# A change to a kernel

A Trainium2 kernel in raw Bass. Each change is traced through the code before it is run; then its result is given, and at the end why.

## The inputs

From the reference program:

~~~python
kernel_name = 'mk_flamingo_gated_d1_seqx_r2_4460f4'
~~~

The reference program's inputs, by name, type and shape:

~~~text
x: float32 [4, 1024, 512]
ctx_1024: float32 [4, 1024, 512]
g_xattn: float32 [1]
g_ffn: float32 [1]
L0_ffn_w_gate: float32 [1536, 512]
L0_ffn_w_up: float32 [1536, 512]
L0_ffn_w_down: float32 [512, 1536]
~~~

## The kernel

This version passes the check below. Parts that the changes do not touch are left out, as marked.

~~~python
from contextlib import ExitStack
import concourse.bass as bass
import numpy as np
from concourse import mybir
ALU = mybir.AluOpType
ACT = mybir.ActivationFunctionType
AX = mybir.AxisListType
F32 = mybir.dt.float32
F16 = mybir.dt.float16
I16 = mybir.dt.int16
U16 = mybir.dt.uint16
B, T, H, NH, HD, I = 4, 1024, 512, 16, 32, 1536
# ... lines 13 to 19 left out
SCALE = float(np.float32(1.0) / np.sqrt(np.float32(HD)))
# ... lines 21 to 81 left out
class Step:
    def __init__(self, g):
# ... lines 84 to 92 left out
        self.high = self.low = self.key_bias = None
        if -1 <= p and p + 2 < NQ:
            if w == 8:
                self.key_bias = p + 2
            elif w in (9, 12):
                self.high = (p + 2, 1, w // 12)
            elif w in ((10, 14) if p >= 0 else (14, 15)):
# ... lines 100 to 106 left out
        self.rope = None
        if 0 <= p and p + 2 < NQ and w in (0, 2, 6, 8, 10, 14):
            k = (0, 2, 6, 8, 10, 14).index(w)
            self.rope = (p + 2, 1 - k // 3, k % 3)
        elif -10 <= g <= -5:
            self.rope = (1, 1 - (g + 10) // 3, (g + 10) % 3)
        self.add = hf - 1 if s == 5 and 1 <= hf < NHALF else None
# ... lines 114 to 119 left out
        self.load_context = p + 3 if w == 1 and 0 <= p and p + 3 < NQ else None
        self.load_columns = p + 3 if w == 6 and 0 <= p and p + 3 < NQ else None
        self.stack = {0: (1, 0), 1: (1, 1), 2: (0, 0), 9: (0, 1)}.get(w) if 0 <= p and p + 1 < NQ else None
        self.rows = self.hm if 0 <= self.hm < NHALF and self.im == 7 else None
# ... lines 124 to 130 left out
        elif s in (1, 2) and 1 <= hf < NHALF:
            self.dens = (hf - 1, s)
        elif last and s in (3, 5, 7):
            self.dens = (hf, s // 2 - 1)
        elif hf == NHALF and s == 1:
            self.dens = (hf - 1, 3)
        self.num_out = hf - 1 if s == 1 and 1 <= hf <= NHALF else None
        self.den_out = hf - 1 if s == (2 if hf == NHALF else 3) and 1 <= hf <= NHALF else None
        self.stats = None
        if w >= 14 and 0 <= p < NQ:
            self.stats = (p, 0, w - 14)
        elif w == 0 and 1 <= p <= NQ:
            self.stats = (p - 1, 0, 2)
        elif p == NQ and 5 <= w < 8:
            self.stats = (p - 1, 1, w - 5)
        elif 6 <= w < 9 and 1 <= p < NQ:
# ... lines 147 to 152 stand in the diff
    for jobs in (layer_norm_jobs(), gate_weight_jobs()):
        for st in steps:
            st.side += jobs.get(st.g, [])
    for i, st in enumerate(steps):
        if 8 * st.qc + st.s == 8 and 1 <= st.p <= NQ and st.p % 4 == 0:
            if st.p < NQ:
                steps[i + 1].aggregate = st.p // 4 - 1
    for b, p in enumerate(DEVIATION_GROUPS):
        for st in steps:
            if st.g == 16 * p + 12:
                st.deviation = b
    return steps
STEPS = all_steps()
TILE_JOBS = other_weight_jobs()
def x_tile(u, lag):
# ... lines 168 to 171 left out
    for st in STEPS:
# ... lines 173 to 176 left out
        if st.low is not None:
            uses.append(("part", *st.low))
    return uses
UNIT_USES = unit_uses()
UNIT = {use: n for n, use in enumerate(UNIT_USES)}
def part_no(p, w, half):
    return 4 * p + 2 * (1 - w) + half + 1
def stack_no(p):
    return 16 * p + 16
def score_no(hf, kt, h):
    return 32 * hf + 4 * kt + h + 1
def max_no(hm, u):
    return 16 * hm + u + 1
def den_no(hf, n):
    return 3 * hf + n + 1
# ... lines 192 to 198 stand in the diff
    return 12 * m + k + 1
def wsc_no(m, n):
    return n if m == 0 else 4 + 6 * (m - 1) + n
ALL_ORDER = ("w0", "x_row", "w1", "w2", "g_row", "s_row", "h_row", "u_row", "o_row")
BY_TENSOR = ("x_row", "u_row", "o_row")
ALL_NO = {}
for name in ALL_ORDER:
    ALL_NO[name] = max(ALL_NO.values(), default=0) + (2 if name in BY_TENSOR else 9)
R1, R2 = 10, 9
class Arena:
    def __init__(self, nc):
        self.nc, self.at, self.end = nc, (nc.sbuf_base + 63) // 64 * 64, nc.sbuf_usable_end // 64 * 64
    def __call__(self, name, shape, dt):
        size = int(np.prod(shape[1:])) * {F32: 4, F16: 2, I16: 2, U16: 2}[dt]
        t = self.nc.alloc_sbuf_tensor_at(name, shape, dt, offset=self.at)
# ... lines 214 to 216 left out
class Kernel:
    def __init__(self, nc, ctx, x, ctx_in, gx, gf, wg, wu, wd, cos_d, sin_d, id_d, bias_d, out):
        self.nc = nc
        self.gx, self.gf, self.w_in = gx, gf, (wg, wu, wd)
        self.cos_d, self.sin_d, self.id_d, self.bias_d = cos_d, sin_d, id_d, bias_d
# ... lines 222 to 229 left out
        self.wt_d = [[nc.dram_tensor(f"wt{m}{j}_scratch", shape, F16).ap() for j in range(2)]
                     for m, shape in enumerate(((I, H), (I, H), (H, I)))]
        self.quad = quad = [ctx.enter_context(nc.psum_tensor(f"quad{i}", [128, 1024], F32)) for i in range(4)]
        self.score = [quad[2][:, 0:512], quad[2][:, 512:1024]]
        self.num, self.den = quad[3][:, 0:512], quad[3][:, 512:1024]
        A = Arena(nc)
        self.ident = A("ident", [128, 128], F32)
        self.gg = A("gg", [128, 2], F32)
        self.tg = A("tg", [128, 2], F32)
        small = A("small", [128, 5, 8], F32)
        self.half, self.eps, self.one_half, self.minus, self.twice = (small[:, i, :] for i in range(5))
# ... lines 241 to 260 left out
        self.cos = A("cos", [128, 8, HD], F32)
        self.sin = A("sin", [128, 8, HD], F32)
        self.ones = A("ones", [128, HD], F32)
# ... lines 264 to 266 left out
        self.cg = [A(f"cg{i}", [128, 8, 128], F32) for i in range(3)]
        self.QA = [A(f"QA{i}", [128, 8, 4, 128], F16) for i in range(2)]
        self.KA = [A(f"KA{i}", [128, 8, 4, 128], F16) for i in range(2)]
        self.Pb = [A(f"P{i}", [128, 4, 512], F32) for i in range(NP - 1)]
        self.bias = nc.alloc_sbuf_tensor_at("bias", [32, T], F32, offset=A.at - 2 * 8192)
        self.biasT = A("biasT", [128, 8, 4, 16], F16)
# ... lines 273 to 291 left out
        A.at = x_and_w
# ... lines 293 to 297 left out
        self.xn = A("xn", [128, 8, 128], F32)
        self.t1 = [A(f"t1{i}", [128, 8, 128], F32) for i in range(2)]
        self.t2 = A("t2", [128, 8, 128], F32)
        self.S = [A(f"S{i}", [128, 8, 4, 4, HD], F16) for i in range(2)]
        self.cg.append(A("cg3", [128, 8, 128], F32))
# ... lines 303 to 306 left out
        A.at = early
# ... lines 308 to 310 left out
        A.at = start
# ... lines 312 to 321 left out
        A.at = gt_at
        self.Wd = [A(f"Wd{i}", [128, OT, H], F16) for i in range(2)]
        assert A.at <= gq_at
        A.at = start
# ... lines 326 to 332 left out
        A.at = x2s_at
# ... lines 334 to 337 left out
        def sem(name):
            return ctx.enter_context(nc.semaphore(name))
        self.d_id, self.d_g, self.d_cs, self.d_bias = sem("d_id"), sem("d_g"), sem("d_cs"), sem("d_bias")
        self.d_cg = [sem(f"d_cg{i}") for i in range(4)]
        self.d_xg = [sem(f"d_xg{i}") for i in range(4)]
        self.d_xl = [sem(f"d_xl{i}") for i in range(NXL)]
        self.d_st = [[sem(f"d_st{i}{j}") for j in range(2)] for i in range(2)]
# ... lines 345 to 359 left out
        self.pe_bias, self.pe_max = sem("pe_bias"), sem("pe_max")
# ... lines 361 to 363 left out
        self.a_tg, self.a_bias = sem("a_tg"), sem("a_bias")
        self.a_xn, self.a_hi, self.a_exp = sem("a_xn"), sem("a_hi"), sem("a_exp")
        self.a_num, self.a_den, self.a_wh = sem("a_num"), sem("a_den"), sem("a_wh")
        self.a_wn, self.a_wi = sem("a_wn"), sem("a_wi")
        self.a_xhi, self.a_ev, self.a_gq = sem("a_xhi"), sem("a_ev"), sem("a_gq")
        self.a_sig, self.a_top, self.a_uabs = sem("a_sig"), sem("a_top"), sem("a_uabs")
        self.a_pab, self.a_uq, self.a_oh = sem("a_pab"), sem("a_uq"), sem("a_oh")
        self.v_aux, self.v_bias, self.v_st1, self.v_mv1 = sem("v_aux"), sem("v_bias"), sem("v_st1"), sem("v_mv1")
        self.v_rope0, self.v_lo, self.v_max, self.v_cm, self.v_row = sem("v_rope0"), sem("v_lo"), sem("v_max"), sem("v_cm"), sem("v_row")
        self.v_rec, self.v_x2, self.v_x2b = sem("v_rec"), sem("v_x2"), sem("v_x2b")
        self.v_sum, self.v_st2, self.v_mv2, self.v_ymax = sem("v_sum"), sem("v_st2"), sem("v_mv2"), sem("v_ymax")
        self.v_wmax, self.v_wsc, self.v_wmul, self.v_wrnd = sem("v_wmax"), sem("v_wsc"), sem("v_wmul"), sem("v_wrnd")
        self.v_wl, self.v_xc, self.v_xq, self.v_xlo = sem("v_wl"), sem("v_xc"), sem("v_xq"), sem("v_xlo")
        self.v_mx, self.v_sgq, self.v_top, self.v_gmax = sem("v_mx"), sem("v_sgq"), sem("v_top"), sem("v_gmax")
        self.v_g2, self.v_q, self.v_pab, self.v_pmax = sem("v_g2"), sem("v_q"), sem("v_pab"), sem("v_pmax")
        self.v_oq, self.v_ol, self.v_out, self.v_all = sem("v_oq"), sem("v_ol"), sem("v_out"), sem("v_all")
# ... lines 380 to 385 stand in the diff
    def bank(self, use, half):
        return self.quad[UNIT[use] % 2][:, 512 * half:512 * half + 512]
    def bank_release(self, use, half):
        n = UNIT[use] - 2
        while n >= 0:
            kind, *a = UNIT_USES[n]
            if kind == "max":
                return self.v_max, max_no(*a)
            if kind == "out":
                return (self.v_x2 if half else self.v_rec), a[0] + 1
            if half == 0:
# ... lines 397 to 402 stand in the diff
        if m == 0:
            return k % 3, k // 3, (0, k - 3) if k >= 3 else None
        n = 24 * (m - 1) + k
        old = ((n - 4) // 24 + 1, (n - 4) % 24) if n >= 4 else (0, 21 + n) if n < 3 else None
        return n % 4, n // 4 + (8 if n % 4 < 3 else 0), old
    def w_tile(self, m, k):
        if m < 2:
            return self.w_in[m][128 * k:128 * k + 128, :]
        return self.w_in[2][128 * (k // 3):128 * (k // 3) + 128, 512 * (k % 3):512 * (k % 3) + 512]
    def x_row_buffer(self, n):
        if n < 8:
            return self.xl[n % NXL], self.d_xl[n % NXL], 16 * (n // NXL) + 16
        return self.xl2[n % 2], self.d_xl2[n % 2], 16 * ((n - 8) // 2) + 16
    def scalar(self, k):
        return self.qs[:, k:k + 1]
def columns(p):
    return p // 4, slice(128 * (p % 4), 128 * (p % 4) + 128)
# ... lines 420 to 431 left out
        until = 48 * step // 25 if step <= 25 else 48 + (48 - LATE) * min(step - 25, 21) // 21
# ... lines 433 to 449 left out
def sync_program(e, K):
    def load_context(p):
        b, c = columns(p)
        if p >= 4:
            e.wait_ge(K.pe_pv, 16 * (p - 4) + 16)
        e.dma_start(K.cg[(p + 1) % 4][:, :, :], K.cr[b, :, :, c]).then_inc(K.d_cg[(p + 1) % 4], 16)
# ... lines 456 to 460 left out
    def load_rows(n):
        if n == 7:
            e.wait_ge(K.v_st1, 1)
        elif n >= 10:
            e.wait_ge(K.v_st1, n - 1)
        tile, sem, _ = K.x_row_buffer(n)
        e.dma_start(tile[:, :], K.x_rows[128 * n:128 * n + 128, :]).then_inc(sem, 16)
    def load_stack(p, w, half):
        if p >= 2:
            e.wait_ge(K.pe_score, score_no(2 * (p - 2) + 1, 7, 3))
        if w:
            e.wait_ge(K.a_kb, p + 1)
        if p == 0 and half == 0:
            e.wait_ge(K.v_aux, 2)
        if p > 0 and (w, half) == (0, 1):
# ... lines 476 to 484 stand in the diff
        row = K.QA[p % 2][100:101, 4 * qc:4 * qc + 4, :, :].rearrange("o i h q -> o (i h) q")
        e.dma_start(row, K.crow[k][0:16, :]).then_inc(K.d_crow[k], 16)
    def load_weight(m, k):
        z, use, old = K.w_buffer(m, k)
        if (m, k) == (0, 0):
            e.wait_ge(K.v_st1, 8)
        if (m, k) == (1, 3):
            e.wait_ge(K.v_st2, 12 * NQ)
        if old is not None:
            m0, k0 = old
            if k0 < 12:
                e.wait_ge(K.v_wmax, w_no(m0, k0))
            else:
                e.wait_ge(K.g_wq, w_no(m0, k0 - 12))
        e.dma_start(K.wl[z][:, :], K.w_tile(m, k % 12)).then_inc(K.d_wl[z], 16)
    def store_weight(m, n):
        for i in range(2):
            src = K.wh[n % 2][i][:, :]
            if m < 2:
                dst = K.wt_d[m][i][128 * n:128 * n + 128, :]
            else:
                dst = K.wt_d[m][i][128 * (n // 3):128 * (n // 3) + 128, 512 * (n % 3):512 * (n % 3) + 512]
            if i == 0:
                e.wait_ge(K.a_wh, w_no(m, n))
            elif m == 0:
                e.wait_ge(K.g_wlo, w_no(m, n))
            else:
                e.wait_ge(K.v_wl, w_no(m - 1, n))
            e.dma_start(dst, src).then_inc(K.d_wh[n % 2][i], 16)
    def load_x(n):
        if n >= NXF:
            e.wait_ge(K.v_xlo, n - NXF + 1)
        if n % 8 == 0:
            e.wait_ge(K.d_x2s, 64 * (n // 8) + 64)
        e.dma_start(K.xf[n % NXF][:, :], K.x2_d[128 * n:128 * n + 128, :]).then_inc(K.d_xf[n % NXF], 16)
# ... lines 520 to 541 stand in the diff
        if st.load_context is not None:
            load_context(st.load_context)
        if st.stack is not None:
            load_stack(st.p + 1, *st.stack)
        if st.load_columns is not None:
            load_x_columns(st.load_columns)
        if st.rows is not None:
            write_rows(st.rows)
        if st.store is not None:
            p = st.store
            b, c = columns(p)
            if p == NQ - 1:
                e.wait_ge(K.v_x2b, 1)
            else:
                e.wait_ge(K.g_x2, 2 * p + 2)
            e.dma_start(K.x2r[b, :, :, c], K.x2s[:, :, :]).then_inc(K.d_x2s, 16)
        if st.ffn_loads:
# ... lines 559 to 561 left out
            for i in range(2):
                for j in range(2):
                    e.wait_ge(K.d_st[i][j], stack_no(NQ - 1))
# ... lines 565 to 617 left out
    def load_wd(part, j):
# ... lines 619 to 623 left out
        rows = slice(128 * j, 128 * j + 128)
        e.dma_start_transpose(K.Wd[part][:, :, rows], K.wt_d[2][part][rows, :]).then_inc(K.d_Wd, 16)
# ... lines 626 to 647 left out
    def load_product(n):
        load_up(n // 4, slice(GW * (n % 4), GW * (n % 4) + GW), GW)
    def load_o(n):
        ch, ot = TODO[n]
        load_up(ot, slice(512 * ch, 512 * ch + 512), 512)
# ... lines 653 to 687 left out
def tensor_program(e, K):
    ident = K.ident[:, :]
    def row_max(hm, u, c):
        p, qc, h, qt = hm // 2, hm % 2, u // 4, u % 4
        use = ("max", hm, u)
        if u == 0:
            if qc == 0:
                e.wait_ge(K.d_st[1][c], stack_no(p))
            if c == 0:
                e.wait_ge(K.d_st[0][qc], stack_no(p))
        if K.bank_release(use, c) and (c == 0 or K.bank_release(use, 1) != K.bank_release(use, 0)):
            e.wait_ge(*K.bank_release(use, c))
        mm = e.matmul(K.bank(use, c), K.QA[p % 2][0:100, 4 * qc + qt, h, :], K.KA[p % 2][0:100, 4 * c:4 * c + 4, h, :],
# ... lines 701 to 703 left out
    def score(hf, kt, h):
# ... lines 705 to 710 left out
        e.matmul(K.score[h % 2], K.KA[p % 2][0:101, kt, h, :],
                 K.QA[p % 2][0:101, 4 * qc:4 * qc + 4, h, :], start=True, stop=True).then_inc(K.pe_score, 1)
    e.wait_ge(K.d_id, 16)
    e.wait_ge(K.d_bias, 16)
    for i in range(8):
        mm = e.transpose(K.score[0][:, 32 * i:32 * i + 32], K.bias[:, 128 * i:128 * i + 128], ident[0:32, 0:32])
    mm.then_inc(K.pe_bias, 1)
# ... lines 718 to 730 left out
    before = None
    for st in STEPS:
        if st.inside:
            score(st.hf, st.s, 0)
            score(st.hf, st.s, 1)
# ... lines 736 to 739 left out
        if st.inside:
            score(st.hf, st.s, 2)
        if st.maxima:
            row_max(st.hm, 2 * st.im + 1, 1)
        if st.inside:
            score(st.hf, st.s, 3)
        if st.s == 1 and st.dens is not None:
            denominators(*st.dens)
        if before is not None and before.inside:
# ... lines 749 to 752 left out
            for h in range(4):
                mm = e.matmul(K.num[32 * h:32 * h + 32, :], K.cg[(p + 1) % 4][:, kt, 32 * h:32 * h + 32],
                              K.Pb[before.g % NP][:, h, :], start=kt == 0, stop=kt == 7)
            mm.then_inc(K.pe_pv, 1)
        if st.out is not None:
            hf = st.out
            for half, src, sem, done in ((0, K.denT, K.a_den, K.pe_tden), (1, K.numT, K.a_num, K.pe_tnum)):
# ... lines 760 to 762 left out
                for i in range(4):
                    mm = e.transpose(ps[:, 128 * i:128 * i + 128], src[:, 128 * i:128 * i + 128], ident)
# ... lines 765 to 767 left out
        before = st
# ... lines 769 to 781 left out
    def turn_column(name):
        e.wait_ge(K.v_all, ALL_NO[name] - 1)
        e.transpose(K.all_bank(name), K.column[:, :], ident).then_inc(K.pe_all, 1)
# ... lines 785 to 807 left out
    def down(ch, i, ot):
# ... lines 809 to 811 left out
        sl = slice(128 * i, 128 * i + 128)
# ... lines 813 to 819 left out
            mm.then_inc(K.pe_down, 1)
    for ot in range(OT):
        for i in range(4):
            down(0, i, ot)
    for ch in range(1, NCH):
        for i in range(4):
            for ot in range(OT):
                down(ch, i, ot)
def scalar_program(e, K):
    def normalize(p, first, last):
        b = p // 4
        for i in range(first, last):
            n = 8 * b + i
            if i == 0:
                e.wait_ge(K.d_xg[p % 4], 16 * (p // 4) + 16)
# ... lines 835 to 840 stand in the diff
                e.wait_ge(K.g_r1, r1_no(0))
            e.activation(K.xn[:, i, :], K.xg[p % 4][:, i, :], ACT.Identity, scale=K.rs1[:, n:n + 1], bias=K.nm1[:, n:n + 1]).then_inc(K.a_xn, 1)
    def key_bias(p):
        if p == 0:
            e.wait_ge(K.v_bias, 1)
            e.wait_ge(K.v_aux, 2)
        else:
            for half in range(2):
                e.wait_ge(K.d_st[1][half], stack_no(p - 1))
# ... lines 850 to 861 stand in the diff
        dst = dst[:, :, 0:3:2, :] if w else dst[:, :, 0:2, :]
        e.activation(dst, src, ACT.Copy).then_inc(K.a_hi, 1)
    def copy_part(p, w, half):
        use = ("part", p, w, half)
        e.wait_ge(K.g_rope, rope_no(p, w))
        e.wait_ge(*K.bank_release(use, 0))
        e.activation(K.bank(use, 0), K.t1[w][:, 4 * half:4 * half + 4, :].rearrange("t i c -> t (i c)"), ACT.Copy).then_inc(K.a_cp, 1)
    def exponent(hf, kt, h):
        pb = (8 * hf + kt) % NP
        n = 8 * hf + kt
        e.wait_ge(K.pe_score, score_no(hf, kt, h))
        if h == 0 and n >= NP:
            m = n - NP
            e.wait_ge(K.pe_pv, m + 1)
            hm, km = m // 8, m % 8
            if hm < NHALF - 1 and km % 3 < 2:
                e.wait_ge(K.g_sum, 3 * hm + km // 3 + 1)
            elif hm < NHALF - 1:
                e.wait_ge(K.d_acc[km // 3], 16 * hm + 16)
            else:
                e.wait_ge(K.v_sum, m // 2 - 4 * (NHALF - 1) + 1)
        e.activation(K.Pb[pb][:, h, :], K.score[h % 2], ACT.Exp, scale=SCALE / (QPOW * KPOW)).then_inc(K.a_exp, 1)
    def high_weight(m, n, src):
        e.wait_ge(K.g_wq, w_no(m, n))
# ... lines 886 to 900 stand in the diff
        if st.inside:
            exponent(st.hf, st.s, 0)
            exponent(st.hf, st.s, 1)
        if st.num_out is not None:
            hf = st.num_out
            e.wait_ge(K.pe_pv, 8 * hf + 8)
            if hf == 0:
                e.wait_ge(K.a_tg, 1)
            else:
                e.wait_ge(K.pe_tnum, hf)
            e.activation(K.numT[:, :], K.num, ACT.Copy, scale=K.tg[:, 0:1]).then_inc(K.a_num, 1)
        if st.den_out is not None:
            hf = st.den_out
            e.wait_ge(K.pe_den, den_no(hf, 3 if hf == NHALF - 1 else 2))
            if hf > 0:
                e.wait_ge(K.pe_tden, hf)
            e.activation(K.denT[:, :], K.den, ACT.Copy).then_inc(K.a_den, 1)
# ... lines 918 to 920 left out
        if st.key_bias is not None:
            key_bias(st.key_bias)
        if st.high is not None:
            high_part(*st.high)
        if st.low is not None:
            copy_part(*st.low)
        for job in st.side:
            if job[0] == "whigh":
                high_weight(*job[1:], K.wq[job[2] % NWQ][:, :])
            if job[0] == "wround":
# ... lines 931 to 934 left out
                e.activation(K.wi[:, :], K.wl[k % 3][:, :], ACT.Copy).then_inc(K.a_wi, 1)
            if job[0] == "wrounded":
                m, k = job[1:]
                e.wait_ge(K.a_wi, 2 * k + 1)
                e.activation(K.wl[k % 3][:, :], K.wi[:, :], ACT.Copy).then_inc(K.a_wi, 1)
            if job[0] == "wnorm_1":
                e.wait_ge(K.v_all, ALL_NO["w0"])
                e.activation(K.wmx[:, 2:3], K.wmx[:, 1:2], ACT.Copy, scale=1.0 / 256.0).then_inc(K.a_wn, 1)
            if job[0] == "wnorm_3":
                e.wait_ge(K.v_wsc, 4)
                e.activation(K.wsc[:, :], K.wsc[:, :], ACT.Copy, scale=K.wmx[:, 3:4]).then_inc(K.a_wn, 1)
        for p, i in st.norm:
            normalize(p, i, i + 1)
    def high_x(n):
# ... lines 949 to 951 left out
        e.activation(K.xs[n % NXS][:, 0:H], K.xf[n % NXF][:, :], ACT.Copy, bias=-MAGIC).then_inc(K.a_xhi, 1)
    def evict(k):
# ... lines 954 to 957 left out
        e.activation(K.ev[k % NEV][:, :], K.quad[k % 4][:, :], ACT.Copy).then_inc(K.a_ev, 1)
# ... lines 959 to 979 left out
    for ot in range(OT):
        for cp in range(4):
            evict(48 + 4 * ot + cp)
            for n in GATE_PLAN[4 * ot + cp]:
                if n < 48:
                    e.wait_ge(K.d_gt[n % NGT], 16 * (n // NGT) + 16)
                    e.activation(view(n), K.gt[n % NGT][:, :], ACT.Copy, scale=rg).then_inc(K.a_gq, 1)
                    e.wait_ge(K.a_gq, n + 1)
                    sigmoid(n, n)
                    if n == 1:
                        e.wait_ge(K.v_all, ALL_NO["s_row"])
                        e.activation(K.top[:, :], K.red[:, 11:12], ACT.Copy, scale=rg).then_inc(K.a_top, 1)
# ... lines 992 to 1019 left out
    def quantize_up(n):
# ... lines 1021 to 1026 left out
        e.activation(K.uq[n % NUQ][:, 0:512], K.uf[u % NUF][:, 0:512], ACT.Copy, scale=ru).then_inc(K.a_uq, 1)
    def high_o(n):
# ... lines 1029 to 1032 left out
        e.activation(K.oh[ch % 2][:, ot, :], K.oq[n % 2][:, :], ACT.Copy).then_inc(K.a_oh, 1)
# ... lines 1034 to 1038 left out
def vector_program(e, K):
    def row_stats(m):
        tile, sem, count = K.x_row_buffer(m)
        e.wait_ge(sem, count)
        e.bn_stats(K.st1[m % 2][:, :], tile[:, :]).then_inc(K.v_st1, 1)
        e.wait_ge(K.v_st1, m + 1)
        e.bn_aggr(K.mv1[:, m, :], K.st1[m % 2][:, :]).then_inc(K.v_mv1, 1)
# ... lines 1046 to 1061 left out
    def low_part(p, w, half):
        rows = slice(4 * half, 4 * half + 4)
        e.wait_ge(K.a_hi, part_no(p, w, half))
        if p > 0:
            e.wait_ge(K.d_st[w][half], stack_no(p - 1))
        dst = K.S[w][:, rows, :, :, :].rearrange("t i h n d -> t (i h) n d")
        src = K.t1[w][:, rows, :].rearrange("t i (h d) -> t (i h) d", d=HD)
        if p > 0:
            e.wait_ge(K.a_cp, part_no(p - 1, w, half))
            src = K.bank(("part", p, w, half), 0).rearrange("t (g d) -> t g d", d=HD)
        e.scalar_tensor_tensor(dst[:, :, 2 - w, :], src, 1.0, dst[:, :, 0, :], ALU.mult, ALU.subtract).then_inc(K.v_lo, 1)
    def centre_x(n):
        e.wait_ge(K.d_xf[n % NXF], 16 * (n // NXF) + 16)
        if n % 8 == 0:
            e.wait_ge(K.g_r2, R2 * (n // 8) + R2)
        e.tensor_scalar(K.xf[n % NXF][:, :], K.xf[n % NXF][:, :], K.mv2[:, n, 0:1], K.rs2[:, n:n + 1], ALU.subtract, ALU.mult).then_inc(K.v_xc, 1)
    for i in range(2):
        e.memset(K.cm[i][:, :], 0.0).then_inc(K.v_cm, 1)
    e.memset(K.S[0][:, :, :, 3, :], QPOW * KPOW).then_inc(K.v_aux, 1)
    e.memset(K.S[1][:, :, :, 3, :], -1.0).then_inc(K.v_aux, 1)
# ... lines 1082 to 1114 stand in the diff
            e.wait_ge(K.pe_all, BY_TENSOR.index(name) + 1)
            e.tensor_reduce(out, K.all_bank(name), AX.X, ALU.max).then_inc(K.v_all, 1)
            return
        n = ALL_NO[name] - 9
        e.tensor_reduce(K.spread[:, :], column.to_broadcast([128, 32]).unsqueeze(2), AX.X, ALU.max).then_inc(K.v_all, 1)
        e.wait_ge(K.v_all, n + 1)
        for i in range(4):
            e.transpose(K.turned[:, 32 * i:32 * i + 32], K.spread[32 * i:32 * i + 32, :]).then_inc(K.v_all, 1)
        e.wait_ge(K.v_all, n + 5)
        for i in range(4):
            e.tensor_reduce(out[32 * i:32 * i + 32, :], K.turned[:, :], AX.X, ALU.max).then_inc(K.v_all, 1)
    def weight_now(job):
        what, m = job[:2]
        wm = K.wmx
        if what == "wmax":
# ... lines 1130 to 1136 left out
        elif what == "wscale" and m > 0:
# ... lines 1138 to 1142 left out
        elif what == "wscale_r":
# ... lines 1144 to 1148 left out
        elif what == "wall":
            e.wait_ge(K.v_wsc, wsc_no(m, 3))
            everywhere(wm[:, 4 * m + 1:4 * m + 2], wm[:, 4 * m:4 * m + 1], f"w{m}")
        elif what == "wnorm_2":
            e.wait_ge(K.a_wn, 1)
            e.reciprocal(wm[:, 3:4], wm[:, 2:3]).then_inc(K.v_wsc, 1)
        elif what == "wnorm":
# ... lines 1156 to 1161 left out
    def low_weight(m, k, src):
# ... lines 1163 to 1166 left out
        e.tensor_tensor(K.wh[h][1][:, :], src, K.wh[h][0][:, :], ALU.subtract).then_inc(K.v_wl, 1)
    def round_weight(m, k):
        z, use, _ = K.w_buffer(m, 12 + k)
        blk = K.wl[z][:, :].rearrange("p (b e) -> p b e", e=32)
        rb = K.wrc[:, 16 * k:16 * k + 16].unsqueeze(2).to_broadcast([128, 16, 32])
        e.wait_ge(K.d_wl[z], 16 * use + 16)
        e.tensor_tensor(blk, blk, rb, ALU.mult).then_inc(K.v_wmul, 1)
        e.wait_ge(K.v_wmul, w_no(m - 1, k))
        e.tensor_scalar(K.wl[z][:, :], K.wl[z][:, :], MAGIC, MAGIC, ALU.add, ALU.subtract).then_inc(K.v_wrnd, 1)
    def aggregate(b):
        e.wait_ge(K.v_st2, stats_no(4 * b + 3))
        e.tensor_reduce(K.ya[b][0], K.rmx[:, :, :], AX.X, ALU.max).then_inc(K.v_mv2, 1)
        e.tensor_reduce(K.ya[b][1], K.rmn[:, :, :], AX.X, ALU.min).then_inc(K.v_mv2, 1)
        for i in range(4 if b == B - 1 else 0, 8):
            e.bn_aggr(K.mv2[:, 8 * b + i, :], K.st2[:, i, :, :].rearrange("p g s -> p (g s)")).then_inc(K.v_mv2, 1)
    def stats_no(p):
        return 12 * p + 12
    for st in STEPS:
# ... lines 1185 to 1190 stand in the diff
            y = K.x2s[:, 4 * qc:4 * qc + 4, :]
            den = K.bank(("out", hf), 0).rearrange("p (i c) -> p i c", c=128)
            num = K.bank(("out", hf), 1).rearrange("p (i h d) -> p i h d", i=4, d=HD)
            e.wait_ge(K.pe_tden, hf + 1)
            if hf > 0:
                e.wait_ge(K.v_x2, hf)
            e.reciprocal(K.rdn[:, :, :], den[:, :, 0::32]).then_inc(K.v_rec, 1)
            e.wait_ge(K.pe_tnum, hf + 1)
            e.wait_ge(K.v_rec, hf + 1)
            if p > 0 and qc == 0:
                e.wait_ge(K.d_x2s, 16 * p)
            e.tensor_tensor(y.rearrange("p i (h d) -> p i h d", d=HD), num, K.rdn[:, :, :].unsqueeze(3).to_broadcast([128, 4, 4, HD]),
                            ALU.mult).then_inc(K.v_x2, 1)
            if hf == NHALF - 1:
                e.wait_ge(K.v_x2, hf + 1)
                e.tensor_tensor(y, y, K.xg[p % 4][:, 4 * qc:4 * qc + 4, :], ALU.add).then_inc(K.v_x2b, 1)
        if st.low is not None:
            low_part(*st.low)
        if st.rows is not None:
            turn_rows(st.rows)
# ... lines 1211 to 1215 left out
        for job in st.side:
            if job[0] == "stat":
                row_stats(job[1])
            elif job[0] in ("wmax", "wscale_r", "wall", "wnorm_2"):
                weight_now(job)
        if st.sum is not None and st.hf == NHALF - 1:
# ... lines 1222 to 1224 left out
            e.tensor_tensor(K.Ps[n % 2][:, :, :], K.Pb[(st.g - 1) % NP][:, :, :], K.Pb[st.g % NP][:, :, :], ALU.add).then_inc(K.v_sum, 1)
        if st.stats is not None:
            p, qc, part = st.stats
            g, c = p % 4, slice(4 * qc, 4 * qc + 4)
# ... lines 1229 to 1243 left out
    def global_max(src, name):
        k = 2 * ("x_row", "g_row", "h_row", "u_row", "o_row", "s_row").index(name)
        e.tensor_reduce(K.red[:, k:k + 1], src, AX.X, ALU.max).then_inc(K.v_q, 1)
# ... lines 1247 to 1269 left out
    def quant_x(n):
# ... lines 1271 to 1273 left out
        e.tensor_scalar(K.xf[n % NXF][:, :], K.xf[n % NXF][:, :], sc["rx"], MAGIC, ALU.mult, ALU.add).then_inc(K.v_xq, 1)
# ... lines 1275 to 1290 left out
    for cp in range(4):
        for ot in range(OT):
# ... lines 1293 to 1300 left out
            for job in TILE_JOBS.get(u, []):
                if job[0] == "wsplit":
                    low_weight(*job[1:], K.wq[job[2] % NWQ][:, :])
                elif job[0] == "wround":
# ... lines 1305 to 1397 left out
    for ch in range(NCH):
        for i in range(4):
            m = 4 * ch + i
            for n in operands_beside(ch, i):
                make_o(n)
            z = m % 8
            ps = K.quad[z // 2][:, 512 * (z % 2):512 * (z % 2) + 512]
            xr = K.xr2[m % NXR][:, :]
            e.wait_ge(K.pe_down, m + 1)
            e.wait_ge(K.d_xr[m % NXR], 16 * (m // NXR) + 16)
            e.scalar_tensor_tensor(xr, ps, sc["fin"], xr, ALU.mult, ALU.add).then_inc(K.v_out, 1)
def gpsimd_program(e, K):
    cb = K.cos[:, :, :].unsqueeze(2).to_broadcast([128, 8, 4, HD])
    sb = K.sin[:, :, :].unsqueeze(2).to_broadcast([128, 8, 4, HD])
    def rope(p, w, part):
        src = K.cg[(p + 1) % 4] if w else K.xn
        v = src[:, :, :].rearrange("p i (h d) -> p i h d", d=HD)
        o1 = K.t1[w][:, :, :].rearrange("p i (h d) -> p i h d", d=HD)
        o2 = K.t2[:, :, :].rearrange("p i (h d) -> p i h d", d=HD)
# ... lines 1417 to 1434 stand in the diff
            if w == 0:
                mm.then_inc(K.g_ropes, 1)
            else:
                mm.then_inc(K.g_ropek, 1)
        else:
# ... lines 1440 to 1446 stand in the diff
    e.memset(K.one_half[:, :], 1.5).then_inc(K.g_half, 1)
    e.memset(K.minus[:, :], -1.0).then_inc(K.g_half, 1)
    e.memset(K.seventh[:, :], 1.0 / 7.0).then_inc(K.g_half, 1)
    e.memset(K.twice[:, :], QPOW / KPOW).then_inc(K.g_half, 1)
    e.memset(K.ones[:, :], 1.0).then_inc(K.g_ones, 1)
    def step_of(out, a, b, op, sem, count):
        if count > 1:
            e.wait_ge(sem, count - 1)
        e.tensor_tensor(out, a, b, op).then_inc(sem, 1)
    def deviation(nw, var, rs, sem, base):
        n = rs.shape[1]
        nw, half = [t[:, 0:n] for t in nw], K.half[:, 0:n]
        step_of(nw[0], var, K.eps[:, 0:n], ALU.add, sem, base + 1)
        step_of(nw[1], nw[0], half, ALU.pow, sem, base + 2)
        step_of(nw[2], nw[1], nw[1], ALU.mult, sem, base + 3)
        step_of(nw[3], nw[2], nw[0], ALU.mult, sem, base + 4)
        step_of(nw[2], nw[3], half, ALU.mult, sem, base + 5)
        step_of(nw[3], nw[2], K.one_half[:, 0:n], ALU.add, sem, base + 6)
        step_of(rs, nw[1], nw[3], ALU.mult, sem, base + 7)
    def deviation_1(first, last, base):
        c = slice(first, last)
        w = [t[:, 0:last - first] for t in K.nwt]
        if base == 0:
# ... lines 1470 to 1473 left out
        deviation(K.nwt, K.mv1[:, c, 1], K.rs1[:, c], K.g_r1, base)
        step_of(K.rs1[:, c], K.rs1[:, c], K.twice[:, 0:last - first], ALU.mult, K.g_r1, base + 8)
        step_of(w[0], K.mv1[:, c, 0], K.rs1[:, c], ALU.mult, K.g_r1, base + 9)
        step_of(K.nm1[:, c], w[0], K.minus[:, 0:last - first], ALU.mult, K.g_r1, base + 10)
    def deviation_2(b):
        c = slice(8 * b, 8 * b + 8)
# ... lines 1480 to 1485 left out
    def weight(job):
        if job[0] == "wscale" and job[1] == 0:
            e.wait_ge(K.v_wmax, 12)
            e.memset(K.wpair[:, :, 1], 1e-12).then_inc(K.g_wsc, 1)
            e.tensor_tensor(K.wpair[:, :, 0], K.wsc[:, :], K.seventh[:, :].to_broadcast([128, 192]), ALU.mult).then_inc(K.g_wsc, 1)
        elif job[0] == "wdivide":
# ... lines 1492 to 1497 left out
            e.tensor_tensor(blk, blk, K.wrc[:, 16 * k:16 * k + 16].unsqueeze(2).to_broadcast([128, 16, 32]), ALU.mult).then_inc(K.g_wdiv, 1)
        elif job[0] == "wscaled":
            m, k = job[1:]
            blk = K.wl[K.w_buffer(m, 12 + k)[0]][:, :].rearrange("p (b e) -> p b e", e=32)
            scale = K.wsc[:, 16 * k:16 * k + 16].unsqueeze(2).to_broadcast([128, 16, 32])
# ... lines 1503 to 1505 left out
                    e.wait_ge(K.a_wn, 2)
            else:
                e.wait_ge(K.v_wrnd, w_no(m - 1, k))
                if k == 0:
                    e.wait_ge(K.v_wsc, wsc_no(m, 6))
            if w_no(m, k) > NWQ:
                if w_no(m, k) - NWQ <= 12:
                    e.wait_ge(K.g_wlo, w_no(m, k) - NWQ)
                else:
                    e.wait_ge(K.v_wl, w_no(m - 1, k) - NWQ)
            e.tensor_tensor(K.wq[k % NWQ][:, :].rearrange("p (b e) -> p b e", e=32), blk, scale, ALU.mult).then_inc(K.g_wq, 1)
        elif job[0] == "wlow":
            m, k = job[1:]
            e.wait_ge(K.a_wh, w_no(m, k))
# ... lines 1520 to 1530 stand in the diff
            e.wait_ge(K.a_exp, score_no(hf, kt, 3))
            e.wait_ge(K.g_sum, sum_no(hf, 2 * n))
            e.dma_start(K.Ps[2 * n][:, :, :], K.Pb[(8 * hf + kt) % NP][:, :, :], accum_op=ALU.add).then_inc(K.d_acc[n], 16)
        if st.rope is not None:
            rope(*st.rope)
        if st.add is not None:
            hf = st.add
            p, qc = hf // 2, hf % 2
            y = K.x2s[:, 4 * qc:4 * qc + 4, :]
            e.wait_ge(K.v_x2, hf + 1)
            e.tensor_tensor(y, y, K.xg[p % 4][:, 4 * qc:4 * qc + 4, :], ALU.add).then_inc(K.g_x2, 1)
        if st.deviation is not None:
            deviation_2(st.deviation)
        for job in st.side:
# ... lines 1545 to 1548 left out
        if st.sum is not None and st.hf < NHALF - 1:
# ... lines 1550 to 1553 left out
            e.tensor_tensor(K.Ps[n][:, :, :], K.Pb[(st.g - 1) % NP][:, :, :], K.Pb[st.g % NP][:, :, :], ALU.add).then_inc(K.g_sum, 1)
# ... lines 1555 to 1558 left out
def flamingo_block_kernel(nc, x, ctx_in, gx, gf, wg, wu, wd, cos_d, sin_d, id_d, bias_d, out):
    with ExitStack() as ctx:
        K = Kernel(nc, ctx, x, ctx_in, gx, gf, wg, wu, wd, cos_d, sin_d, id_d, bias_d, out)
# ... lines 1562 to 1578 left out
def constants():
    inv = (1.0 / np.float32(10000.0) ** (np.arange(0, HD, 2, dtype=np.float32) / np.float32(HD))).astype(np.float32)
    ang = np.outer(np.arange(T, dtype=np.float32), inv).astype(np.float32)
    ang = np.concatenate([ang, ang], axis=-1).astype(np.float64)
    cos, sin = np.cos(ang).astype(np.float32), np.sin(ang).astype(np.float32)
    sin[:, :HD // 2] *= -1
    tab = lambda a: np.ascontiguousarray(a.reshape(8, 128, HD).transpose(1, 0, 2))
# ... lines 1586 to 1590 left out
    return {"cos": tab(cos), "sin": tab(sin), "ident": np.eye(128, dtype=np.float32),
# ... lines 1592 to 1607 left out
~~~

## The check

Each version is built for the chip and then run in the instruction-level simulator with its race detector on. The run must end, and the outputs must be finite and agree with the reference within bounds. A version can fail by a data race, a semaphore race, a deadlock, NaN or inf, wrong values, a read of memory that it has not written, or a refusal by the build. The simulator fills memory that was never written with NaN and refuses most reads of bytes that still belong to an earlier tile. The race detector takes semaphore waits and drains, with what follows from them, as order. Queue order serves between TensorE's matmuls and transposes, except in the row-tile case below; on another engine it does not order a compute instruction's write after an earlier compute instruction's read, whatever the distance. It also counts as data races, when nothing orders them, two engines on one PSUM bank and 32-partition quadrant, reads included; two matmuls from different row tiles of one tiling mode into one bank and quadrant; and two Pool instructions in which different Q7 cores both read or both write the same 16 partitions, the cores being counted from each operand's start partition. A wait on an engine's compute instruction covers its earlier compute instructions. Most reads of SBUF or PSUM bytes last written under another tensor's name are refused, padding included.

## Change 1, to the kernel above

~~~diff
--- before.py
+++ after.py
@@ -147,6 +147,7 @@
             self.stats = (p - 1, 1, w - 6)
         self.aggregate = self.deviation = None
         self.ffn_loads = (hf, s) == (NHALF - 1, 6)
+        self.last_queries = g == -7
 DEVIATION_GROUPS = (6, 13, 14)
 def all_steps():
     steps = [Step(g) for g in range(-8 - LEAD, 8 * NHALF + 8)]
@@ -192,7 +193,7 @@
 def sum_no(hf, n):
     return 3 * hf + (1, 3, 2)[n]
 def rope_no(p, w):
-    return 1 if p == 0 else 2 * p + 1 - w
+    return 2 * p - w
 def r1_no(b):
     return R1 * (b + 2)
 def w_no(m, k):
@@ -380,6 +381,7 @@
         self.g_half, self.g_ones, self.g_rope, self.g_ropes = sem("g_half"), sem("g_ones"), sem("g_rope"), sem("g_ropes")
         self.a_cp = sem("a_cp")
         self.g_ropek, self.a_kb, self.v_cs = sem("g_ropek"), sem("a_kb"), sem("v_cs")
+        self.g_rope0 = sem("g_rope0")
         self.g_sum, self.g_x2, self.g_r1, self.g_r2 = sem("g_sum"), sem("g_x2"), sem("g_r1"), sem("g_r2")
         self.g_wq = sem("g_wq")
         self.g_wsc, self.g_wdiv, self.g_wlo = sem("g_wsc"), sem("g_wdiv"), sem("g_wlo")
@@ -397,6 +399,10 @@
                 return self.v_lo, part_no(*a)
             n -= 2
         return None
+    def stack(self, p, w, half):
+        rows = slice(4 * half, 4 * half + 4)
+        return ((self.QA, self.KA)[w][p % 2][:, rows, :, :].rearrange("c i h t -> c (i h) t"),
+                self.S[w][:, rows, :, :, :].rearrange("t i h n d -> t (i h n d)"))
     def all_bank(self, name):
         return self.quad[2 if name == "x_row" else 0][:, 0:128]
     def w_buffer(self, m, k):
@@ -476,9 +482,8 @@
             e.wait_ge(K.d_acc[1], 16 * (2 * p - 2) + 16)
         e.wait_ge(K.a_hi, part_no(p, w, half))
         e.wait_ge(K.v_lo, part_no(p, w, half))
-        rows = slice(4 * half, 4 * half + 4)
-        dst = (K.QA, K.KA)[w][p % 2][:, rows, :, :].rearrange("c i h t -> c (i h) t")
-        e.dma_start_transpose(dst, K.S[w][:, rows, :, :, :].rearrange("t i h n d -> t (i h n d)")).then_inc(K.d_st[w][half], 16)
+        dst, src = K.stack(p, w, half)
+        e.dma_start_transpose(dst, src).then_inc(K.d_st[w][half], 16)
     def write_rows(hf):
         p, qc, k = hf // 2, hf % 2, hf % 2
         e.wait_ge(K.v_row, 4 * hf + 4)
@@ -520,22 +525,23 @@
     def turn_x(n):
         e.wait_ge(K.v_xlo, n + 1)
         e.dma_start_transpose(K.x_hl[:, :, 128 * n:128 * n + 128], K.xs[n % NXS][:, :]).then_inc(K.d_xt[n % NXS], 16)
-    e.dma_start(K.ident[:, :], K.id_d).then_inc(K.d_id, 16)
-    e.dma_start(K.gg[:, 0:1], K.gx.rearrange("(a n) -> a n", a=1).to_broadcast([128, 1])).then_inc(K.d_g, 16)
-    e.dma_start(K.gg[:, 1:2], K.gf.rearrange("(a n) -> a n", a=1).to_broadcast([128, 1])).then_inc(K.d_g, 16)
-    load_context(0)
-    e.dma_start(K.bias[:, :], K.bias_d).then_inc(K.d_bias, 16)
     e.dma_start(K.cos[:, :, :], K.cos_d).then_inc(K.d_cs, 16)
     e.dma_start(K.sin[:, :, :], K.sin_d).then_inc(K.d_cs, 16)
     for n in range(4):
         load_rows(n)
+    load_context(0)
     load_x_columns(0)
+    e.dma_start(K.ident[:, :], K.id_d).then_inc(K.d_id, 16)
+    e.dma_start(K.bias[:, :], K.bias_d).then_inc(K.d_bias, 16)
+    e.dma_start(K.gg[:, 0:1], K.gx.rearrange("(a n) -> a n", a=1).to_broadcast([128, 1])).then_inc(K.d_g, 16)
+    e.dma_start(K.gg[:, 1:2], K.gf.rearrange("(a n) -> a n", a=1).to_broadcast([128, 1])).then_inc(K.d_g, 16)
     for n in range(4, 8):
         load_rows(n)
     load_context(1)
     load_x_columns(1)
-    for w, half in ((1, 0), (1, 1), (0, 0), (0, 1)):
-        load_stack(0, w, half)
+    load_stack(0, 1, 0)
+    load_stack(0, 0, 0)
+    load_stack(0, 0, 1)
     load_context(2)
     load_x_columns(2)
     for st in STEPS:
@@ -835,6 +841,7 @@
                 e.wait_ge(K.g_r1, R1 if p == 0 else r1_no(b))
                 if p == 1:
                     e.wait_ge(K.v_rope0, 7)
+                    e.wait_ge(K.g_rope0, 1)
                 elif p > 1:
                     e.wait_ge(K.g_ropes, p - 1)
             if p == 0 and i == 4:
@@ -850,12 +857,15 @@
         g = p % 4
         e.activation(K.S[1][:, :, :, 3, 0:4], K.biasT[:, :, :, 4 * g:4 * g + 4].rearrange("t i n h -> t i h n"), ACT.Copy).then_inc(K.a_kb, 1)
     def high_part(p, w, half):
-        if p == 0 and w == 0:
-            e.wait_ge(K.v_rope0, 4 * half + 4)
+        if p > 0:
+            e.wait_ge(K.g_rope, rope_no(p, w))
+            e.wait_ge(K.d_st[w][half], stack_no(p - 1))
+        elif w:
+            e.wait_ge(K.v_rope0, 4)
+        elif half == 0:
+            e.wait_ge(K.v_rope0, 8)
         else:
-            e.wait_ge(K.g_rope, rope_no(p, w))
-        if p > 0:
-            e.wait_ge(K.d_st[w][half], stack_no(p - 1))
+            e.wait_ge(K.g_rope0, 2)
         rows = slice(4 * half, 4 * half + 4)
         src = K.t1[w][:, rows, :].rearrange("t i (h d) -> t (i h) d", d=HD).unsqueeze(2).to_broadcast([128, 16, 2, HD])
         dst = K.S[w][:, rows, :, :, :].rearrange("t i h n d -> t (i h) n d")
@@ -886,15 +896,17 @@
         if 6 * m + n // 2 > 0:
             e.wait_ge(K.d_wh[n % 2][0], 16 * (6 * m + n // 2))
         e.activation(K.wh[n % 2][0][:, :], src, ACT.Copy).then_inc(K.a_wh, 1)
+    e.wait_ge(K.pe_bias, 1)
+    e.activation(K.biasT[:, :, 0:2, :], K.score[0][:, 0:256].rearrange("t (i n h) -> t i n h", n=2, h=16), ACT.Copy).then_inc(K.a_bias, 1)
+    normalize(0, 0, 4)
+    high_part(0, 1, 0)
+    key_bias(0)
+    high_part(0, 1, 1)
+    high_part(0, 0, 0)
+    e.wait_ge(K.v_lo, part_no(0, 1, 1))
+    e.dma_start_transpose(*K.stack(0, 1, 1)).then_inc(K.d_st[1][1], 16)
     e.wait_ge(K.d_g, 32)
     e.activation(K.tg[:, :], K.gg[:, :], ACT.Tanh).then_inc(K.a_tg, 1)
-    e.wait_ge(K.pe_bias, 1)
-    e.activation(K.biasT[:, :, 0:2, :], K.score[0][:, 0:256].rearrange("t (i n h) -> t i n h", n=2, h=16), ACT.Copy).then_inc(K.a_bias, 1)
-    key_bias(0)
-    normalize(0, 0, 4)
-    high_part(0, 1, 0)
-    high_part(0, 1, 1)
-    high_part(0, 0, 0)
     normalize(0, 4, 8)
     high_part(0, 0, 1)
     for st in STEPS:
@@ -1082,33 +1094,36 @@
     e.wait_ge(K.d_cs, 32)
     for table in (K.cos, K.sin):
         e.tensor_scalar(table[:, :, :], table[:, :, :], KPOW, None, ALU.mult).then_inc(K.v_cs, 1)
+    for n in range(4):
+        row_stats(n)
+    def first_rotation(src, t1, rows, base):
+        n = rows.stop - rows.start
+        v = src[:, rows, :].rearrange("p i (h d) -> p i h d", d=HD)
+        o1 = t1[:, rows, :].rearrange("p i (h d) -> p i h d", d=HD)
+        o2 = K.t2[:, rows, :].rearrange("p i (h d) -> p i h d", d=HD)
+        cb = K.cos[:, rows, :].unsqueeze(2).to_broadcast([128, n, 4, HD])
+        sb = K.sin[:, rows, :].unsqueeze(2).to_broadcast([128, n, 4, HD])
+        e.tensor_tensor(o1, v, cb, ALU.mult).then_inc(K.v_rope0, 1)
+        if base:
+            e.wait_ge(K.v_rope0, base)
+        e.tensor_tensor(o2[:, :, :, 0:16], v[:, :, :, 16:32], sb[:, :, :, 0:16], ALU.mult).then_inc(K.v_rope0, 1)
+        e.tensor_tensor(o2[:, :, :, 16:32], v[:, :, :, 0:16], sb[:, :, :, 16:32], ALU.mult).then_inc(K.v_rope0, 1)
+        e.wait_ge(K.v_rope0, base + 3)
+        e.tensor_tensor(t1[:, rows, :], t1[:, rows, :], K.t2[:, rows, :], ALU.add).then_inc(K.v_rope0, 1)
+    e.wait_ge(K.v_cs, 2)
+    e.wait_ge(K.d_cg[1], 16)
+    first_rotation(K.cg[1], K.t1[1], slice(0, 8), 0)
     e.wait_ge(K.pe_bias, 1)
     e.wait_ge(K.a_bias, 1)
     bias = K.score[0][:, 0:256].rearrange("t (i n h) -> t i n h", n=2, h=16)
     e.tensor_tensor(K.biasT[:, :, 2:4, :], bias, K.biasT[:, :, 0:2, :], ALU.subtract).then_inc(K.v_bias, 1)
-    for n in range(8):
-        row_stats(n)
-    def first_queries(half):
-        rows = slice(4 * half, 4 * half + 4)
-        v = K.xn[:, rows, :].rearrange("p i (h d) -> p i h d", d=HD)
-        o1 = K.t1[0][:, rows, :].rearrange("p i (h d) -> p i h d", d=HD)
-        o2 = K.t2[:, rows, :].rearrange("p i (h d) -> p i h d", d=HD)
-        cb = K.cos[:, rows, :].unsqueeze(2).to_broadcast([128, 4, 4, HD])
-        sb = K.sin[:, rows, :].unsqueeze(2).to_broadcast([128, 4, 4, HD])
-        e.wait_ge(K.a_xn, 4 * half + 4)
-        e.tensor_tensor(o1, v, cb, ALU.mult).then_inc(K.v_rope0, 1)
-        e.wait_ge(K.g_rope, 1)
-        e.tensor_tensor(o2[:, :, :, 0:16], v[:, :, :, 16:32], sb[:, :, :, 0:16], ALU.mult).then_inc(K.v_rope0, 1)
-        e.tensor_tensor(o2[:, :, :, 16:32], v[:, :, :, 0:16], sb[:, :, :, 16:32], ALU.mult).then_inc(K.v_rope0, 1)
-        e.wait_ge(K.v_rope0, 4 * half + 3)
-        e.tensor_tensor(K.t1[0][:, rows, :], K.t1[0][:, rows, :], K.t2[:, rows, :], ALU.add).then_inc(K.v_rope0, 1)
-    e.wait_ge(K.v_cs, 2)
-    first_queries(0)
+    e.wait_ge(K.a_xn, 4)
+    first_rotation(K.xn, K.t1[0], slice(0, 4), 4)
     low_part(0, 1, 0)
     low_part(0, 1, 1)
     low_part(0, 0, 0)
-    first_queries(1)
-    low_part(0, 0, 1)
+    for n in range(4, 8):
+        row_stats(n)
     def everywhere(out, column, name):
         if name in BY_TENSOR:
             e.tensor_reduce(K.column[:, :], column.to_broadcast([128, 128]).unsqueeze(2), AX.X, ALU.max).then_inc(K.v_all, 1)
@@ -1185,6 +1200,8 @@
         if st.maxima:
             row_max(st.hm, 2 * st.im)
             row_max(st.hm, 2 * st.im + 1)
+        if st.last_queries:
+            low_part(0, 0, 1)
         if st.out is not None:
             hf = st.out
             p, qc = hf // 2, hf % 2
@@ -1417,18 +1434,16 @@
         if part == 0:
             if w:
                 e.wait_ge(K.d_cg[(p + 1) % 4], 16 * (p // 4) + 16)
-                if p == 0:
-                    e.wait_ge(K.v_cs, 2)
             else:
                 e.wait_ge(K.a_xn, 8 * p + 8)
-            if p > 0:
-                e.wait_ge(K.a_hi, part_no(p - 1, w, 1))
-                e.wait_ge(K.v_lo, part_no(p - 1, w, 1))
+            e.wait_ge(K.a_hi, part_no(p - 1, w, 1))
+            e.wait_ge(K.v_lo, part_no(p - 1, w, 1))
             e.tensor_tensor(o1, v, cb, ALU.mult)
         elif part == 1:
             if (p, w) == (1, 1):
                 e.wait_ge(K.v_rope0, 8)
-            elif p > 0:
+                e.wait_ge(K.g_rope0, 2)
+            else:
                 e.wait_ge(K.g_rope, rope_no(p, w) - 1)
             e.tensor_tensor(o2[:, :, :, 0:16], v[:, :, :, 16:32], sb[:, :, :, 0:16], ALU.mult)
             mm = e.tensor_tensor(o2[:, :, :, 16:32], v[:, :, :, 0:16], sb[:, :, :, 16:32], ALU.mult)
@@ -1440,7 +1455,7 @@
             if w == 0:
                 e.wait_ge(K.g_ropes, p)
             else:
-                e.wait_ge(K.g_ropek, p + 1)
+                e.wait_ge(K.g_ropek, p)
             e.tensor_tensor(K.t1[w][:, :, :], K.t1[w][:, :, :], K.t2[:, :, :], ALU.add).then_inc(K.g_rope, 1)
     e.memset(K.half[:, :], -0.5).then_inc(K.g_half, 1)
     e.memset(K.eps[:, :], 1e-5).then_inc(K.g_half, 1)
@@ -1520,11 +1535,22 @@
             if k >= 2:
                 e.wait_ge(K.d_wh[k % 2][1], 16 * (k // 2))
             e.tensor_tensor(K.wh[k % 2][1][:, :], K.wq[k % NWQ][:, :], K.wh[k % 2][0][:, :], ALU.subtract).then_inc(K.g_wlo, 1)
-    rope(0, 1, 0)
-    rope(0, 1, 1)
+    def second_queries():
+        rows = slice(4, 8)
+        v = K.xn[:, rows, :].rearrange("p i (h d) -> p i h d", d=HD)
+        o1 = K.t1[0][:, rows, :].rearrange("p i (h d) -> p i h d", d=HD)
+        o2 = K.t2[:, rows, :].rearrange("p i (h d) -> p i h d", d=HD)
+        e.wait_ge(K.a_xn, 8)
+        e.wait_ge(K.v_cs, 2)
+        e.tensor_tensor(o1, v, cb[:, rows], ALU.mult)
+        e.wait_ge(K.v_rope0, 4)
+        e.tensor_tensor(o2[:, :, :, 0:16], v[:, :, :, 16:32], sb[:, rows, :, 0:16], ALU.mult)
+        e.tensor_tensor(o2[:, :, :, 16:32], v[:, :, :, 0:16], sb[:, rows, :, 16:32], ALU.mult).then_inc(K.g_rope0, 1)
+        e.wait_ge(K.g_rope0, 1)
+        e.tensor_tensor(K.t1[0][:, rows, :], K.t1[0][:, rows, :], K.t2[:, rows, :], ALU.add).then_inc(K.g_rope0, 1)
     deviation_1(0, 4, 0)
-    rope(0, 1, 2)
     deviation_1(4, 8, R1)
+    second_queries()
     for st in STEPS:
         if st.accumulate is not None:
             hf, n, kt = st.accumulate
~~~

### Trace

1. The hunks in order.
- `Step` gains `last_queries = g == -7`.
- `rope_no` becomes `2 * p - w`.
- New semaphore `g_rope0`, and helper `stack(p, w, half)` giving the QA/KA destination and S source, also used in `load_stack`.
- Sync: initial loads reordered (cos, sin, rows, context, columns, then ident, bias, gg); `load_stack(0, 1, 1)` leaves this queue.
- `normalize(1)` also waits `g_rope0 >= 1`; `high_part` gets p = 0 waits on `v_rope0` 4, 8 and `g_rope0` 2.
- Scalar prologue: reordered, with an ACT-issued transpose of stack (0,1,1) on `d_st[1][1]`.
- Vector: rotates the first keys and query rows 0-3; `row_stats` 4-7 and `low_part(0, 0, 1)` move later.
- Pool: rope for p = 0 removed; `second_queries` rotates query rows 4-7 after both deviations.

2. Count of `g_rope`. The Pool ropes now start at p = 1, key first: (1,1) gives 1, (1,0) gives 2, (2,1) gives 3. `rope_no` gives 1, 2, 3. The t2 release wait `rope_no(p, w) - 1` is 1 for (1,0) and 2 for (2,1), each naming the previous final add. `g_ropek` is incremented once per p from 1, so `wait_ge(K.g_ropek, p)` is exact; `g_ropes` stays at p. At any later p the pattern is the same, so the renumbering is consistent.

3. `v_rope0` by hand. Keys: o1 gives 1, the two o2 halves 2 and 3, wait 3, add gives 4. Queries with base 4: o1 gives 5, wait 4 covers the key add's read of t2 before t2 rows 0-3 are rewritten, o2 gives 6 and 7, wait 7, add gives 8. Does any reader use an old number? `high_part(0,1,*)` waits 4, `high_part(0,0,0)` waits 8, and `normalize(1)` waits 7, after the last Vector read of xn. All agree.

4. `second_queries` on Pool. It reads xn rows 4-7 after `a_xn >= 8`, and the tables after `v_cs >= 2`. Its o1 write goes to t1[0] rows 4-7, which Vector does not touch. t2 rows 4-7 were used by the key rotation; `wait_ge(K.v_rope0, 4)` closes that. The second o2 increments `g_rope0`, and waiting 1 covers the earlier multiplies. All operands start at partition 0 and span the same partitions, so each Q7 core keeps to its own 16. The final add gives 2, which `high_part(0,0,1)` waits for.

5. Reuse by rope(1,1). t1[1] was read by `high_part(0,1,*)` and `low_part(0,1,*)`: part 0 waits `a_hi` and `v_lo` at `part_no(0,1,1)` = 2. t2 was last read by Vector (8) and Pool (2), both waited in part 1. For (1,0), part 0 waits `a_hi` 4 and `v_lo` 4. Overwriting xn by `normalize(1)` waits both readers, 7 and 1. Closed.

6. The ACT transpose of S[1] rows 4-7. Its source has four columns: 0 and 2 from `high_part(0,1,1)`, 1 from `low_part(0,1,1)`, and 3 from the -1 memset plus `key_bias(0)`. The only wait is `v_lo >= 2`. Does it cover the ACT writes, which queue order alone does not complete? `low_part(0,1,1)` waited `a_hi >= 2`; that is `high_part(0,1,1)`, which stands after `key_bias(0)` on ACT, so the wait covers both. The memset is earlier on Vector than the counted low part. All four columns are complete.

7. Mixed increments of `d_st[1][1]`. The first 16 comes from ACT, the second from SP's `load_stack(1,1,1)`. That one waits `a_hi` at `part_no(1,1,1)` = 6, and `high_part(1,1,1)` waits `d_st[1][1] >= 16`. The second increment therefore cannot overtake the first. Rewriting column 3 is also guarded: `key_bias(1)` waits both halves at 16.

8. Two transposing streams. SP's (0,1,0) can be in flight with ACT's (0,1,1), and nothing orders them against each other. The Trainium skill's page on DMA says transposes issued from SP and ACT in flight together can silently corrupt both destinations on the chip. The check runs in the simulator, and its stated race rules name no such pair; the two destinations and sources are disjoint halves. This is a hardware hazard, not an ordering fault on shared bytes.

9. Prologue cycle test. Vector: row_stats 0-3, key rotation (needs `d_cg[1]`, from SP's early `load_context(0)`), `a_bias`, v_bias, `a_xn >= 4`. ACT: `pe_bias`, biasT, `normalize(0,0,4)` on `g_r1 >= 10` from Pool's first deviation, fed by rows 0-3. Then ACT needs `v_rope0` 4, `v_bias` 1, `v_rope0` 8; none needs a later ACT action. Vector's low parts need `a_hi` 1, 2, 3, which follow. Then rows 4-7, Pool's second deviation, `normalize(0,4,8)`, `second_queries`, `high_part(0,0,1)`. SP loads row 7 after `v_st1 >= 1`, early enough. `d_g` is loaded before rows 4-7 and blocks nothing. No cycle.

10. The moved `low_part(0,0,1)`. SP stops at `load_stack(0,0,1)`, wanting `v_lo >= 4`, until Vector reaches g = -7. Do earlier Vector steps need SP's later loads? Row maxima for hm = 0 need `d_st[1][0]`, `d_st[1][1]` and `d_st[0][0]`, all from earlier transposes; query half 1 is needed first at hm = 1. `context(2)` and `columns(2)`, behind the stop, serve later p. LEAD, the hm formula and the job tables are left out, so whether a row-statistics or weight job stands in a step before -7 cannot be read; no printed line places one there. Pool's rope(1,0,0) falls at g = -7 and waits `v_lo` 4, given by Vector in that same step without needing Pool's result.

11. Could `v_lo` order break, with a p = 1 low part earlier than part 4? For p = -1, high (1,1,0) stands at w = 9, which is g = -7, and its low part waits `a_hi` 5. `last_queries` stands before `st.low` in the Vector step. Counts stay in order.

12. PSUM and statistics. score[0] is written by TensorE, read by ACT, then by Vector after `a_bias`; `v_bias` still precedes every low part, and therefore every stack and later score. `row_stats` reuses `st1[m % 2]`: the wait on `v_st1` of row m - 1 covers the aggregate of row m - 2, and splitting the loop at 4 leaves that intact.

13. Weighing. No printed line gives a race, a wrong count or a refusal. The remaining risks are an unseen side job before g = -7, and the concurrent transposes, which the check as described would not see. The riskiest new access is the ACT-issued transpose reading S[1]; `wait_ge(K.v_lo, part_no(0, 1, 1))` closes it through `a_hi`. The forecast is that the version passes.

Verdict before the run: it passes the check (chance of passing: 77 in 100).

### Result

The version failed with a data race.

~~~text
RaceCondition: Serialization hazard (transpose DMA then transpose DMA): the earlier instruction completes at semaphore $121 >= 16 and engine Activation has only waited for $121 >= 0 when the current instruction issues; two descriptor streams (different issuing engines or SWDGE queues) may have crossbar transposes in flight at the same time. On trn2 both complete with status ok while whole source rows can land in the wrong columns of both destinations. Make that engine wait for the value the earlier instruction completes at, its full completion count: a smaller count, or waiting only until the earlier instruction has issued, is not enough.
Earlier instruction:
I-220 :  SP DmaTransposeAnt wait:S[v_lo]>=1 out=[dt.float16@KA0_89_set:[[4096, 128], [128, 16], [1, 128]]] in=[dt.float16@S1_140_set:[[4096, 128], [1, 2048]]] tile_src_rows=16 tile_src_cols=128  update:S[d_st10]+=16
Current instruction:
I-15998 : ACT DmaTransposeAnt wait:S[v_lo]>=2 out=[dt.float16@KA0_89_set+2048:[[4096, 128], [128, 16], [1, 128]]] in=[dt.float16@S1_140_set+2048:[[4096, 128], [1, 2048]]] tile_src_rows=16 tile_src_cols=128  update:S[d_st11]+=16
~~~

## Trying a fix

Step 8 found this fault: I-220, SP's `load_stack(0, 1, 0)`, completes at $121 >= 16 (`d_st10`), while I-15998 on ACT waited for 0. ACT needs that full count; the same slip recurs when SP issues `load_stack(0, 0, 0)` without `d_st11` at 16.

~~~diff
--- before.py
+++ after.py
@@ -541,4 +541,5 @@
     load_x_columns(1)
     load_stack(0, 1, 0)
+    e.wait_ge(K.d_st[1][1], 16)
     load_stack(0, 0, 0)
     load_stack(0, 0, 1)
@@ -905,4 +906,5 @@
     high_part(0, 0, 0)
     e.wait_ge(K.v_lo, part_no(0, 1, 1))
+    e.wait_ge(K.d_st[1][0], 16)
     e.dma_start_transpose(*K.stack(0, 1, 1)).then_inc(K.d_st[1][1], 16)
     e.wait_ge(K.d_g, 32)
~~~

The transposes now run SP, ACT, SP, each handover at a full count of 16. SP's first transpose needs only earlier ACT work and `v_lo` 1, and ACT's needs nothing behind SP's new wait, so no cycle arises. Later increments of both semaphores stay behind `high_part` waits at 16. The remaining risk is a hidden fault: likely an unseen side job before g = -7 that needs a load behind SP's stop. Chance of passing: 82 in 100.

The patched version passed the check.

The run confirms that the version with both waits passes; it was not run on a chip, and neither wait was tried alone. The patch cures the fault: the ACT transpose stays and gives up its overlap with SP's neighbouring transposes. The printed lines show no other place to mend. The forecast's "needs only earlier ACT work and `v_lo` 1" is false: `load_stack(0, 1, 0)` also waits for `K.v_aux` at 2. Its "no cycle arises" also rested on the body of `load_x_columns`, which stands before that transpose on SP and is left out; the run that passed bears it out.

## Why change 1 failed

The deciding rule is in the Trainium skill's DMA page: transposes issued from SP and from ACT are two streams, and the later stream's first transpose must wait for the earlier one's full completion count. In the starting kernel, the printed DMA transposes were all on SP, which protected them. A chip would be exposed too: the page reports corrupted destinations with status ok, measured on trn2. This kernel was not run on one.

The trace in hindsight. Step 8 went wrong. It named the pair, the skill page's rule and the missing order, then dismissed them: "The check runs in the simulator, and its stated race rules name no such pair". It assumed that a hazard absent from the listed race rules goes unchecked, and used disjoint bytes as a reason, although the rule does not depend on shared bytes.

Step 13 repeated the error with "which the check as described would not see", and gave as riskiest access the S[1] read, closed by a wait that orders only the data. Its "No printed line gives a race" was therefore false as well. Step 8 also stopped at one pair and passed over SP's next transpose, which the patched version orders too.

Step 4's "which Vector does not touch" is too wide: `low_part(0, 0, 1)` later reads `t1[0]` rows 4-7 on Vector, behind `a_hi` at 4, so nothing races there.

The counts of steps 2, 3, 6 and 7 recount correctly.

To carry over. When a change leaves transposes on more than one stream (SP's, ACT's, or a GpSimd queue's gathers with transpose), look at each handover for a wait on the earlier stream's full completion count before the later stream's first transpose, even where the bytes are disjoint. A documented chip hazard found unordered should count as a fault, not be set aside because the check's summary omits it.
